# A change to a kernel

A Trainium2 kernel in raw Bass for eight cores. Each change is traced through the code before it is run; then its result is given, and at the end why.

## The inputs

From the reference program:

~~~python
kernel_name = 'mk_conv_seq_d4_conv_nchw192_r4_0d51c8'
~~~

The reference program's inputs, by name, type and shape, before any split over the cores:

~~~text
x: float32 [8, 48, 16, 16]
L0_conv_norm1_g: float32 [48]
L0_conv_norm1_b: float32 [48]
L0_conv_qkv_w: float32 [144, 48]
L0_conv_qkv_b: float32 [144]
L0_conv_proj_w: float32 [48, 48]
L0_conv_proj_b: float32 [48]
L0_conv_rpb_table: float32 [225, 6]
L0_conv_temperature: float32 [6, 1, 1]
L0_conv_norm2_g: float32 [48]
L0_conv_norm2_b: float32 [48]
L0_conv_fc1_w: float32 [192, 48]
L0_conv_fc1_b: float32 [192]
L0_conv_fc2_w: float32 [48, 192]
L0_conv_fc2_b: float32 [48]
L1_conv_gamma: float32 [48]
L1_conv_beta: float32 [48]
L1_conv_w_qkv: float32 [144, 48]
L1_conv_w_dw: float32 [144, 1, 3, 3]
L1_conv_b_dw: float32 [144]
L1_conv_w_proj: float32 [48, 48]
L1_conv_temperature: float32 [8, 1, 1]
L2_conv_x_proj_weight: float32 [4, 38, 48]
L2_conv_dt_projs_weight: float32 [4, 48, 6]
L2_conv_dt_projs_bias: float32 [4, 48]
L2_conv_A_logs: float32 [192, 16]
L2_conv_Ds: float32 [192]
L2_conv_ln_g: float32 [1, 48, 1, 1]
L2_conv_ln_b: float32 [1, 48, 1, 1]
L3_conv_norm1_g: float32 [48]
L3_conv_norm1_b: float32 [48]
L3_conv_w_sed: float32 [16, 48, 48]
L3_conv_proj_w: float32 [48, 48]
L3_conv_proj_b: float32 [48]
L3_conv_norm2_g: float32 [48]
L3_conv_norm2_b: float32 [48]
L3_conv_fc1_w: float32 [48, 192]
L3_conv_fc1_b: float32 [192]
L3_conv_fc2_w: float32 [192, 48]
L3_conv_fc2_b: float32 [48]
~~~

## The kernel

This version passes the check below. Parts that the changes do not touch are left out, as marked.

~~~python
from contextlib import ExitStack
import numpy as np
import concourse.bass as bass
import concourse.mybir as mybir
F32 = mybir.dt.float32
F32R = mybir.dt.float32r
BF16 = mybir.dt.bfloat16
I32 = mybir.dt.int32
ALU = mybir.AluOpType
ACT = mybir.ActivationFunctionType
AX = mybir.AxisListType
CORES = 8
C = 48
SIDE = 16
TOK = SIDE * SIDE
HT = TOK // 2
HB = 64
R = HB + C
# ... lines 19 to 21 left out
WT = WS * WS
# ... lines 23 to 43 left out
NST, RDT, KDIR = 16, 6, 4
DB = 8
EB = C // DB
CB = 2
NCB = EB // CB
NCHUNK = KDIR * NCB
POS = 16
NWIN = TOK // POS
# ... lines 52 to 77 left out
PLACE = {name: (g, *MAPS[g][0][name]) for g, parts in GROUPS.items() for name, _ in parts}
GAMMAS = ("a_g1", "a_g2", "b_g", "c_g", "d_g1", "d_g2")
def build(nc, drams, out):
    ctx = ExitStack()
    with ctx:
        def sb(name, shape, dt=F32):
            return ctx.enter_context(nc.sbuf_tensor(name, shape, dt))
# ... lines 85 to 88 left out
        half_rows = [slice(0, C), slice(HB, HB + C)]
        def w(name, rows=slice(0, R), part=0, n=None):
            g, at, size = PLACE[name]
            n = size if n is None else n
            return tiles[g][rows, at + part * n:at + (part + 1) * n]
# ... lines 94 to 127 left out
        low = sb("low", [128, H0, WT])
# ... lines 129 to 144 left out
        xp = sb("xp", [R, 2, PROWS * SIDE])
# ... lines 146 to 156 left out
        xb = sb("xb", [R, HT])
        xbt = sb("xbt", [R, HT])
        x_dup = sb("x_dup", [R, TOK])
        wdt = sb("wdt", [R, 2, 2, 128])
        wrep = sb("wrep", [R, 4 * KDIR, DB, NST])
        a_col = sb("a_col", [128, KDIR * EB])
        d_sum = sb("d_sum", [R, 1])
        skip = sb("skip", [R, 2 * HB])
# ... lines 165 to 172 stand in the diff
        drive = sb("drive", [128, NB, CB, TOK])
        state = sb("state", [128, NB, CB, TOK])
        weighed = sb("weighed", [128, NB, CB, TOK])
        xc = sb("xc", [R, HT])
        xn3 = sb("xn3", [R, POS, NWIN])
# ... lines 178 to 182 left out
        psum = ctx.enter_context(nc.psum_tensor("psum", [128, 8 * 512], F32))
        bank = [psum[:, i * 512:(i + 1) * 512] for i in range(8)]
        S = {name: sem(name) for name in (
            "first_in norm_in qk_in window_in conv_in step_in scan_in mix_in out_stored idle_set wqk_set a_w1_set d_w1_set centre_set "
            "cd_set fold_mm folded w2_folded biased_copied below_set xnb_set x2b_set x3b_set cent_copied halved_set tmask_set zeroed dropped_set wc_set wrep_set "
            "a_exp a_neg d_sum_set skip_set selr_set qk_mm v_mm qk_squared len_mm len_floor len_root len_root2 len_step qk_united "
            "qk_normed kx_even kx_odd v_copied score_mm biased_mm top_a8 top_cut top_b_first logit_set logit_less row_max "
            "prob_exp prob_T prob_Tc_dve prob_Tc_act av_mm av_rden av_normed o_T o_copied proj_mm x2_set fc1_mm gelu_set fc2_mm l0_out img_dve "
# ... lines 191 to 197 stand in the diff
        class Norm:
            def __init__(self, number, cent, var, width=HT):
                self.at, self.cent, self.var = number + 1, bank[cent][0:R, 0:width], bank[var][0:R, 0:width]
# ... lines 201 to 207 stand in the diff
        def norm_variance(pe, n):
            pe.wait_ge(N["sq"], n.at)
            pe.matmul(n.var, w("avg"), sq[:, n.n], start=True, stop=True).then_inc(N["var"], 1)
# ... lines 211 to 218 left out
        def norm_squares(dve, n, count):
# ... lines 220 to 222 left out
            dve.tensor_tensor(sq[:, n.n], n.cent, cent_sb[:, n.n], ALU.mult).then_inc(N["sq"], 1)
        def norm_vector(dve, n):
            dve.wait_ge(N["root"], n.at)
            dve.tensor_tensor(unit[:, n.n], n.cent, root[:, n.n], ALU.mult).then_inc(N["unit"], 1)
            dve.wait_ge(N["root2"], n.at)
            dve.scalar_tensor_tensor(out=step[:, n.n], in0=n.var, scalar=EPS, in1=root2[:, n.n],
                                     op0=ALU.add, op1=ALU.mult).then_inc(N["step"], 1)
            dve.wait_ge(N["step"], n.at)
            dve.wait_ge(N["unit"], n.at)
            dve.scalar_tensor_tensor(out=scaled[:, n.n], in0=step[:, n.n], scalar=-3.0, in1=unit[:, n.n],
                                     op0=ALU.add, op1=ALU.mult).then_inc(N["scaled"], 1)
            dve.wait_ge(N["scaled"], n.at)
        def norm_out(dve, n, dst, beta):
            norm_vector(dve, n)
            dve.tensor_scalar(dst, scaled[:, n.n], n.gamma, w(beta), ALU.mult, ALU.add).then_inc(N["out"], 1)
# ... lines 238 to 252 left out
        def place_image(half, copy, upper):
            dy, dx = ((1, 1), (1, -1)) [upper] if copy == 0 else ((1, 0), (0, 0))[upper]
            at = (half * WS + dy) * SIDE
            dst = xp[half_rows[upper], copy, at:at + HT].rearrange("p (r w) -> p r w", w=SIDE)
            src = scaled[half_rows[half], 0:HT].rearrange("p (r w) -> p r w", w=SIDE)
            return dst[:, :, max(dx, 0):SIDE + min(dx, 0)], src[:, :, max(-dx, 0):SIDE - max(dx, 0)]
# ... lines 259 to 279 left out
        S2_BANK, NPROB = (1, 2, 3, 5), 4
        NS2 = len(S2_BANK)
        AV1, LESS = 4, 0
# ... lines 283 to 302 stand in the diff
            return ap[:, half * HT:(half + 1) * HT]
        def turned(ap):
            return ap.rearrange("p (r w) -> p w r", w=SIDE)
        BC_BANK = 4
        def by_half(first, at=0):
            return psum[:, first * 512:(first + 2) * 512].rearrange("p (s n) -> p s n", s=2)[:, :, at:at + HT]
        def halves(ap):
# ... lines 310 to 321 stand in the diff
                weighed_i, state_i = halves(weighed_i), halves(state_i)
            return engine.tensor_tensor(weighed_i, state_i, c, ALU.mult)
        def weigh_states(engine, n, c):
            return engine.tensor_tensor(weighed[:, n % NB, :, :], state[:, n % NB, :, :], c.unsqueeze(1).to_broadcast([128, CB, TOK]), ALU.mult)
        def of_parity(src, z, by_column):
            return src.rearrange("p (w z h) -> p z w h", z=2, h=SIDE)[:, z] if by_column else src[:, z::2]
        def y_of_parity(z, by_column):
            y = bank[Y][z * HB:(z + 1) * HB, 0:HT]
            return y.rearrange("p (h w) -> p w h", h=SIDE) if by_column else y
        SIGNS = 7
        MIX_DVE, MIX_ACT, MIX_POOL = ((0, 0), (1, 0)), ((0, 1),), ((1, 1),)
        def place_mix(z, upper):
            dst = xn3[half_rows[upper], :, :].rearrange("p (a b z) n -> p z b a n", a=4, b=2)[:, 1 - z if upper else z]
            return dst, scaled[half_rows[z], 0:HT].rearrange("p (b a n) -> p b a n", b=2, a=4)
# ... lines 336 to 341 left out
        LESS_AT = (0, 1, 2, 3, 0)
        def max_parts(g):
            return [numbers(0)[:, :, slice(*LESS_HEADS[g]), i] for i in range(2)]
        def less_rows(g):
            return slice(LESS_HEADS[g][0] % HG1 * HB, ((LESS_HEADS[g][1] - 1) % HG1 + 1) * HB)
        def less_copy(g):
            rows, at = less_rows(g), LESS_AT[g] * 128
            return q_less[rows, LESS_HEADS[g][0] // HG1, :], bank[LESS][rows, at:at + 128].bitcast(BF16)
        def numbers(side):
            return wide[:, 0:4 * SIDE_AT].rearrange("p (m s h x) -> p m s h x", m=2, s=2, h=H1)[:, :, side, :, NPLACE:NPLACE + 2]
# ... lines 352 to 359 stand in the diff
        IMG_POOL = ((0, 1, 1), (1, 1, 1))
        block = ctx.enter_context(nc.Block())
        @block.sync
        def _(sync):
            for g in ("first", "norm", "qk", "window", "step", "conv", "scan", "mix"):
# ... lines 365 to 369 left out
        def _(pe):
            def keep_clock(products, free, quarters=4):
                for _ in range(products):
                    pe.matmul(bank[free][:, 0:quarters * 128], idle[:, :], idle[:, :].unsqueeze(1).to_broadcast([128, quarters, 128]), start=True, stop=True)
# ... lines 374 to 382 left out
            def shift(beta):
                return w(beta).to_broadcast([R, HT])
# ... lines 385 to 594 left out
            def step_sizes(pair, odd):
                for half in range(2):
                    rows = half_rows[half]
# ... lines 598 to 616 stand in the diff
            pe.wait_ge(S["xbt_set"], 1)
            step_sizes(0, 1)
# ... lines 619 to 648 stand in the diff
                    mm = pe.matmul(y_of_parity(z, d % 2), w("selc", all_rows, q * CB + i, HB), of_parity(weighed[:, n % NB, i, :], z, d % 2),
                                   start=False, stop=n == LAST and i == CB - 1)
                return mm
            def sum_states(n):
                pe.wait_ge(S["weighed_set"], n + 1)
# ... lines 654 to 689 stand in the diff
            keep_clock(1, DL_BANK[0])
            pe.wait_ge(S["weighed_first"], 1)
            sum_block(LAST - 1, 0)
            pe.wait_ge(S["last_weighed"], 1)
            sum_block(LAST, 0)
            pe.wait_ge(S["weighed_set"], LAST)
            sum_block(LAST - 1, 1).then_inc(S["y_mm"], 1)
            pe.wait_ge(S["last_weighed"], 2)
            sum_block(LAST, 1).then_inc(S["y_mm"], 1)
# ... lines 699 to 714 left out
            for to, half_weights in ((bank[5], lambda z: ident[0:R, z * HB:(z + 1) * HB]), (bank[6], lambda z: w("centre2", part=z, n=HB))):
# ... lines 716 to 722 left out
            for jp in SIGNED_ORDER:
                if jp < DVE_JP:
                    pe.wait_ge(S["signed_dve"], jp + 1)
                else:
                    pe.wait_ge(S["signed_pool"], jp - DVE_JP + 1)
# ... lines 728 to 749 left out
        def _(act):
# ... lines 751 to 810 left out
            for half, copy, upper in IMG_ACT:
                dst, src = place_image(half, copy, upper)
                act.activation(dst, src, ACT.Identity, scale=halved[half_rows[half], 2:3], bias=w("b_b", half_rows[half])).then_inc(S["img_act"], 1)
            act.preload_act_table_set("natural_log_exp_and_others")
            def place_high(m):
                act.wait_ge(S["high1"], m + 1)
                act.activation(skewed(m).rearrange("p s h (n d) -> p s h n d", d=D1),
                               by_head(chigh[:, m, :]).unsqueeze(3).to_broadcast([128, 2, H1, 3, D1]), ACT.Copy).then_inc(S["split1"], 1)
            def place_middle(m):
                act.wait_ge(S["res1"], m + 1)
                act.activation(placed(m, 0, QPLACE[1]), by_head(cres[:, m, :])[:, 0].unsqueeze(2).to_broadcast([128, H1, 2, D1]), ACT.Copy).then_inc(S["split2_q"], 1)
# ... lines 822 to 826 left out
            for m in range(2):
                act.activation(v1_cells(m, 0), bank[2 + m][:, 2 * C:QKV].rearrange("p (h d) -> p h d", d=D1), ACT.Copy).then_inc(S["v1_copied"], 1)
            act.wait_ge(S["spread_mm"], 1)
            act.activation(qk_st[:, 0, 1, :], spread(0, 1).bitcast(BF16), ACT.Copy).then_inc(S["spread_first"], 1)
            for hp in range(1, HP1):
                act.wait_ge(S["spread_mm"], hp + 1)
                act.activation(qk_st[:, hp, :, :].rearrange("p s n -> p (s n)"), bank[4 + hp][:, 0:TOK].bitcast(BF16), ACT.Copy).then_inc(S["spread_act"], 1)
            act.wait_ge(S["less_mm"], 1)
            act.activation(q_less[:, 0, :], bank[LESS][:, 0:128].bitcast(BF16), ACT.Copy).then_inc(S["less_first"], 1)
# ... lines 836 to 841 left out
            act.activation(av1[:, :], bank[AV1][:, 0:HT], ACT.Copy).then_inc(S["av1_copied"], 1)
# ... lines 843 to 845 left out
            for half in range(2):
                act.activation(x_dup[half_rows[0], half * HT:(half + 1) * HT], xb[half_rows[half], :], ACT.Copy).then_inc(S["xdup_act"], 1)
            def soft_plus(p):
                act.wait_ge(S["z_mm"], 2 * p + 2)
                act.wait_ge(S["dt_bias_set"], 1)
# ... lines 851 to 879 stand in the diff
                a.then_inc(S["decay_set"], 1)
            soft_plus(0)
# ... lines 882 to 900 stand in the diff
            act.wait_ge(S["zeroed"], NZERO)
            for z, upper in MIX_ACT:
                dst, src = place_mix(z, upper)
                act.activation(dst, src, ACT.Identity, scale=halved[half_rows[z], 4:5], bias=w("d_b1", half_rows[z])).then_inc(S["img_act"], 1)
# ... lines 905 to 914 left out
        def _(dve):
            dve.memset(idle[:, :], 0.0).then_inc(S["idle_set"], 1)
            dve.wait_ge(S["norm_in"], 16)
            dve.tensor_scalar(halved[:, :], w("gammas"), -0.5, None, ALU.mult).then_inc(S["halved_set"], 1)
            norm_out(dve, norm0, xn[:, :], "a_b1")
            dve.wait_ge(S["qk_in"], 16)
            dve.tensor_scalar(tmask[:, :], w("headmask"), w("a_temp"), 0.25, ALU.mult, ALU.mult).then_inc(S["tmask_set"], 1)
# ... lines 922 to 924 left out
            def unite(i):
                t = KEYS_FIRST[i]
                dve.wait_ge(S["len_root"], i + 1)
                dve.tensor_tensor(qk_unit[:, own_cols(t)], bank[2 + 4 * t][0:R, 0:HT], qk_root[:, own_cols(t)], ALU.mult).then_inc(S["qk_united"], 1)
            def step_of_length(i):
# ... lines 930 to 932 left out
                dve.tensor_tensor(qk_step[:, own_cols(t)], qk_len[:, own_cols(t)], qk_root2[:, own_cols(t)], ALU.mult).then_inc(S["len_step"], 1)
            def unit_length(i):
# ... lines 935 to 937 left out
                dve.scalar_tensor_tensor(out=qk_n[:, own_cols(t)], in0=qk_step[:, own_cols(t)], scalar=-3.0, in1=qk_unit[:, own_cols(t)],
                                         op0=ALU.add, op1=ALU.mult).then_inc(S["qk_normed"], 1)
# ... lines 940 to 1000 left out
            dve.tensor_copy(selr[:, :], w("selr")).then_inc(S["selr_set"], 1)
# ... lines 1002 to 1020 left out
            for half, copy, upper in IMG_DVE:
                dst, src = place_image(half, copy, upper)
# ... lines 1023 to 1028 left out
            def split_middle(m):
                dve.wait_ge(S["res1"], m + 1)
                dve.tensor_copy(placed(m, 1, KPLACE[1]), by_head(cres[:, m, :])[:, 1].unsqueeze(2).to_broadcast([128, H1, 2, D1])).then_inc(S["split2_k"], 1)
            def split_low(m):
# ... lines 1033 to 1036 left out
                dve.tensor_tensor(placed(m, 1, KPLACE[2])[:, :, 0, :], rest[:, 1], placed(m, 1, KPLACE[1])[:, :, 0, :], ALU.subtract).then_inc(S["split3"], 1)
# ... lines 1038 to 1062 left out
            dve.tensor_tensor(on1[:, :], av1[0:R, :], rden1[:, :], ALU.mult).then_inc(S["normed1"], 1)
            dve.wait_ge(S["proj1_mm"], 1)
            dve.wait_ge(S["l0_out"], 1)
            dve.tensor_tensor(xb[:, :], bank[7][0:R, 0:HT], xa[:, :], ALU.add).then_inc(S["l1_out"], 1)
            dve.tensor_tensor(xbt[:, :].rearrange("p (w r) -> p w r", w=SIDE), turned(bank[7][0:R, 0:HT]), turned(xa[:, :]), ALU.add).then_inc(S["xbt_set"], 1)
            up, down = half_rows
            dve.wait_ge(S["delta_set"], 1)
# ... lines 1070 to 1120 stand in the diff
                weigh_block(dve, LAST, i, by_half(BC_BANK, HT)).then_inc(S["last_weighed"], 1)
            norm_vector(dve, norm2)
            dve.wait_ge(S["cd_set"], 1)
            dve.tensor_scalar(xc[:, :], scaled[:, 0:HT], norm2.gamma, cd_shift[:, 0:1], ALU.mult, ALU.add).then_inc(N["out"], 1)
            norm_vector(dve, norm3)
            dve.wait_ge(S["mix_in"], 16)
            for z, upper in MIX_DVE:
                dst, src = place_mix(z, upper)
                dve.tensor_scalar(dst, src, halved[half_rows[z], 4:5], w("d_b1", half_rows[z]), ALU.mult, ALU.add).then_inc(S["img_dve"], 1)
# ... lines 1130 to 1133 left out
            for jp in range(DVE_JP):
                dve.tensor_tensor(signed[:, jp, :, :], xn3[:, :, :], bank[SIGNS][0:R, jp * POS:(jp + 1) * POS].unsqueeze(2).to_broadcast([R, POS, NWIN]),
                                  ALU.mult).then_inc(S["signed_dve"], 1)
# ... lines 1137 to 1144 left out
        def _(pool):
            for i, (dst, value) in enumerate(FILLS):
                if i:
                    pool.wait_ge(S["zeroed"], i)
                pool.memset(dst, value).then_inc(S["zeroed"], 1)
# ... lines 1150 to 1152 left out
            pool.tensor_scalar(low[:, :, :], heads(w("a_rpb", all_rows)), 1.0, -TOPK_DROP, ALU.mult, ALU.add).then_inc(S["dropped_set"], 1)
            pool.wait_ge(S["conv_in"], 16)
            pool.tensor_tensor(wt[:, :], w("b_wqkv"), w("b_temp"), ALU.mult).then_inc(S["wc_set"], 1)
            pool.wait_ge(S["wc_set"], 1)
            pool.tensor_tensor(bias_t[:, :], w("b_bias", slice(0, 1)), w("b_temp", slice(0, 1)), ALU.mult).then_inc(S["wc_set"], 1)
            pool.wait_ge(S["wc_set"], 2)
            pool.tensor_tensor(wc[:, :, :], w("b_wdw").rearrange("p (t n) -> p t n", t=NTP), wt[:, :].unsqueeze(1).to_broadcast([R, NTP, QKV]),
                               ALU.mult).then_inc(S["wc_set"], 1)
# ... lines 1161 to 1164 left out
            pool.tensor_copy(wrep[:, :, :, :], w("c_wbc").rearrange("p (d n) -> p d n", n=NST).unsqueeze(2)
                             .to_broadcast([R, 4 * KDIR, DB, NST])).then_inc(S["wrep_set"], 1)
# ... lines 1167 to 1175 left out
            for half, copy, upper in IMG_POOL:
                dst, src = place_image(half, copy, upper)
                if half:
                    pool.wait_ge(S["img_pool"], half)
                pool.tensor_scalar(dst, src, halved[half_rows[half], 2:3], w("b_b", half_rows[half]), ALU.mult, ALU.add).then_inc(S["img_pool"], 1)
            pool.wait_ge(S["img_pool"], 2)
            pool.wait_ge(S["spread_mm"], HP1)
            for g, of in enumerate(LESS_HEADS):
                mine = nmx1[:, :, slice(*of)]
# ... lines 1185 to 1191 left out
                pool.tensor_tensor(max_parts(g)[1], mine, max_parts(g)[0], ALU.subtract).then_inc(S["mx_mid"], 1)
            pool.wait_ge(S["mx_mid"], len(LESS_HEADS))
            pool.wait_ge(S["l1_out"], 1)
            for half in range(2):
                if half:
# ... lines 1197 to 1248 stand in the diff
                    weigh_block(pool, n, 0, c).then_inc(S["weighed_first"], 1)
                    pool.wait_ge(S["weighed_first"], 1)
                    weigh_block(pool, n, 1, c).then_inc(S["weighed_set"], 1)
            pool.wait_ge(S["weighed_set"], LAST)
            pool.wait_ge(S["mix_in"], 16)
            pool.wait_ge(N["scaled"], 5)
            for i, (z, upper) in enumerate(MIX_POOL):
                if i:
                    pool.wait_ge(S["img_pool"], len(IMG_POOL) + i)
                dst, src = place_mix(z, upper)
                pool.tensor_scalar(dst, src, halved[half_rows[z], 4:5], w("d_b1", half_rows[z]), ALU.mult, ALU.add).then_inc(S["img_pool"], 1)
# ... lines 1260 to 1262 left out
            for jp in range(DVE_JP, JP):
                pool.tensor_tensor(signed[:, jp, :, :], xn3[:, :, :], w("sign", part=jp, n=POS).unsqueeze(2).to_broadcast([R, POS, NWIN]),
                                   ALU.mult).then_inc(S["signed_pool"], 1)
def _cd_sign_table(n):
# ... lines 1267 to 1271 left out
    def mult(a, b):
# ... lines 1273 to 1279 left out
def _layouts(v):
# ... lines 1281 to 1285 left out
        for half in range(2):
            put(name)[half * HB:half * HB + C] = np.reshape(value, (C, n))
    def matrix(name, value):
        for half in range(2):
# ... lines 1290 to 1307 left out
    for half in range(2):
# ... lines 1309 to 1311 left out
        for to in (0, HB):
# ... lines 1313 to 1329 left out
        for half in range(2):
# ... lines 1331 to 1339 left out
        for half in range(2):
            put(name)[ONE, half * HB:half * HB + C] = qkvb[t * C:(t + 1) * C]
    column("a_temp", np.repeat(a["temperature"].reshape(H0), D0))
    for half in range(2):
# ... lines 1344 to 1349 left out
    for half in range(2):
# ... lines 1351 to 1360 left out
    for half in range(2):
        rows = slice(half * HB, half * HB + C)
        put("b_wqkv")[rows] = b["w_qkv"].T
        for part, taps in enumerate(TAP_PARTS):
# ... lines 1365 to 1372 left out
        for half in range(2):
# ... lines 1374 to 1378 left out
    for half in range(2):
        for which in range(2):
# ... lines 1381 to 1386 left out
        for half in range(2):
# ... lines 1388 to 1393 left out
def kernel(**inputs):
# ... lines 1395 to 1403 left out
    _, at, n = PLACE["x"]
# ... lines 1405 to 1407 left out
        for half in range(2):
# ... lines 1409 to 1411 left out
    halves = np.stack([r["out"] for r in results])
    y = np.stack([halves[:, 0:C], halves[:, HB:HB + C]], axis=2).reshape(CORES, C, 4, 4, 4, 4)
    return np.ascontiguousarray(y.transpose(0, 1, 4, 2, 5, 3)).reshape(CORES, C, SIDE, SIDE)
~~~

## The check

Each version is built for the chip and then run in the instruction-level simulator with its race detector on. The run must end, and the outputs must be finite and agree with the reference within bounds. A version can fail by a data race, a semaphore race, a deadlock, NaN or inf, wrong values, a read of memory that it has not written, or a refusal by the build. The simulator fills memory that was never written with NaN and refuses most reads of bytes that still belong to an earlier tile.

## Change 1, to the kernel above

~~~diff
--- before.py
+++ after.py
@@ -165,8 +165,8 @@
         selr = sb("selr", [R, EB * 128], F32R)
         delta = sb("delta", [R, 2, TOK])
         du = sb("du", [R, 2, TOK])
-        dl_hl = sb("dl_hl", [R, KDIR, TOK], F32R)
-        du_hl = sb("du_hl", [R, KDIR, TOK], F32R)
+        dl_hl = sb("dl_hl", [R, 2, KDIR // 2, TOK], F32R)
+        du_hl = sb("du_hl", [R, 2, KDIR // 2, TOK], F32R)
         rep = sb("rep", [128, KDIR, 2, TOK])
         NB = 4
         assert CB == 2
@@ -191,7 +191,7 @@
             "img_act img_pool ident_b_set k_ones conv_mm high1 split1 res1 split2_q split2_k split3 spread_mm "
             "spread_first spread_act spread_dve v1_copied s1_mm s1_max mx_hi mx_mid less_mm less_first less_copied s2_mm exp1 av1_mm v1_zeroed v1_ones "
             "av1_copied sums_mm rden1_set normed1 proj1_mm l1_out wd_mm wd_set z_mm xbt_set xdup_act xdup_pool bc_mm b_first c_first bc_copied delta_set du_set "
-            "dl_hi dl_lo_first dl_lo du_hi_first du_hi du_lo_first du_lo dl_rep du_rep dt_bias_set decay_set drive_set state_set weighed_set weighed_first last_weighed y_mm dl_hi_first dl_rep_first b_mm state_first decay_first signed_dve signed_pool "
+            "dl_hi dl_lo du_hi du_lo dl_rep du_rep dt_bias_set decay_set drive_set drive_pool state_set weighed_set weighed_first last_weighed y_mm dl_rep_first du_rep_first b_mm state_first decay_first signed_dve signed_pool "
             "signs_set sed_mm sed_gelu out_set "
         ).split()}
         N = {n: sem(f"norm_{n}") for n in "cent sq var root root2 unit step scaled out".split()}
@@ -201,7 +201,7 @@
                 self.n = slice(0, width)
                 self.gamma = halved[:, number:number + 1]
                 self.centred = (S["y_mm"], NCHUNK) if number == 3 else (N["cent"], number + (number < 3))
-        Y, DL_BANK, DU_BANK = 1, (2, 3, 6), (7, 0)
+        Y, DL_BANK, DU_BANK = 1, (3, 2, 6), (7, 0)
         NDL = len(DL_BANK)
         norm0, norm0b, norm1 = Norm(0, 0, 1), Norm(1, 0, 1), Norm(2, 0, 1)
         norm2, norm3, norm3b = Norm(3, Y, 0), Norm(4, 2, 3), Norm(5, 6, 7)
@@ -283,20 +283,31 @@
         def v1_cells(m, ones):
             first, width, n = ((0, HB + D1, D1), (C, HB + 1, 1))[ones]
             return v1[:, m, first:first + H1 * width].rearrange("p (h x) -> p h x", x=width)[:, :, 0:n]
-        TURN = (0, 1, 3, 2)
+        TURN = ((0, 1), (3, 2))
+        NPAIR = NCHUNK // 2
         def chunk(n):
-            return TURN[n // NCB], n % NCB
+            pair, second = n // 2, n % 2
+            return TURN[pair // NCB][second], pair % NCB
         LAST = NCHUNK - 1
+        POOL_DRIVES = (3, 9)
+        def drive_done(n):
+            if n in POOL_DRIVES:
+                return S["drive_pool"], POOL_DRIVES.index(n) + 1
+            return S["drive_set"], CB + n - sum(k < n for k in POOL_DRIVES)
         def decay_at(n):
             return bank[DL_BANK[n % NDL]]
         def decay_block(n, i):
             return (bank[DL_BANK[2]] if n == 0 and i == 0 else decay_at(n))[:, i * TOK:(i + 1) * TOK]
-        def drive_block(i):
-            return bank[DU_BANK[i]][:, i * TOK:(i + 1) * TOK]
+        def drive_at(n):
+            return bank[DU_BANK[n % 2]]
+        def drive_block(n, i):
+            if n == 0 and i == 1:
+                return bank[Y][:, HT:HT + TOK]
+            return drive_at(n)[:, i * TOK:(i + 1) * TOK]
         def restart_column(n):
-            return TOK - (n // NCB >= 2)
-        def moving_steps(d):
-            return slice(1, TOK) if d < 2 else slice(0, TOK - 1)
+            return TOK - (n // 2 >= NCB)
+        def moving_steps(phase):
+            return slice(0, TOK - 1) if phase else slice(1, TOK)
         def along(ap, half, by_column):
             if by_column:
                 return ap.rearrange("p (w h) -> p w h", w=SIDE)[:, :, half * WS:(half + 1) * WS]
@@ -310,12 +321,16 @@
             return ap.rearrange("p (s n) -> p s n", s=2)
         def column_major(ap):
             return ap.rearrange("p (s w h) -> p w s h", s=2, w=SIDE)
-        def copied_bc(engine_copy, turn, which):
-            d = TURN[turn]
+        def bc_at(d, which):
+            return d % 2 * TOK + which * HT
+        def copied_bc(engine_copy, d, which):
             if d % 2:
                 dst = rep[:, d, which, :].rearrange("p (w s h) -> p s w h", s=2, w=SIDE)
-                return engine_copy(dst, by_half(BC_BANK, which * HT).rearrange("p s (w h) -> p s w h", w=SIDE))
-            return engine_copy(halves(rep[:, d, which, :]), by_half(BC_BANK, which * HT))
+                return engine_copy(dst, by_half(BC_BANK, bc_at(d, which)).rearrange("p s (w h) -> p s w h", w=SIDE))
+            return engine_copy(halves(rep[:, d, which, :]), by_half(BC_BANK, bc_at(d, which)))
+        def drive_in(engine, n):
+            return engine.tensor_tensor(drive[:, n % NB, :, :], drive_at(n).rearrange("p (i n) -> p i n", i=CB),
+                                        rep[:, chunk(n)[0], 0, :].unsqueeze(1).to_broadcast([128, CB, TOK]), ALU.mult)
         def weigh_block(engine, n, i, c):
             weighed_i, state_i = weighed[:, n % NB, i, :], state[:, n % NB, i, :]
             if n == LAST:
@@ -352,8 +367,8 @@
         FILLS = (
             (vj[:, :, :, :, 2 * D0:AVW], 0.0), (vj[0:HB, :, :, :, 2 * D0], 1.0), (vj[HB:128, :, :, :, 2 * D0 + 1], 1.0),
             (on0[:, :], 0.0), (xp[:, :, :], 0.0), (wide[:, :], 0.0), (one_row[:, :], 1.0), (on1[:, :], 0.0),
-            (dl_hl[32:64, :, :].bitcast(F32), 0.0), (du_hl[32:64, :, :].bitcast(F32), 0.0), (xn3[32:64, :, :], 0.0),
-            (x_dup[32:64, :], 0.0), (dl_hl[:, 0:2, 0:1].bitcast(F32), 0.0), (dl_hl[:, 2:4, TOK - 1:TOK].bitcast(F32), 0.0))
+            (xn3[32:64, :, :], 0.0), (x_dup[32:64, :], 0.0),
+            (dl_hl[:, :, 0, 0:1].bitcast(F32), 0.0), (dl_hl[:, :, 1, TOK - 1:TOK].bitcast(F32), 0.0))
         NZERO = len(FILLS)
         IMG_DVE = ((0, 0, 0), (0, 0, 1), (1, 0, 0), (1, 0, 1))
         IMG_ACT = ((0, 1, 0), (1, 1, 0))
@@ -598,19 +613,12 @@
                     mm = pe.matmul(bank[2 * pair + half][odd * HB:(odd + 1) * HB, 0:HT], wdt[rows, half, pair, odd * HB:(odd + 1) * HB],
                                    (xb, xbt)[odd][rows, :], start=True, stop=True)
                 mm.then_inc(S["z_mm"], 1)
-            def replicate_bc(turn, parts=(0, 1)):
-                d = TURN[turn]
-                if turn == 1:
-                    pe.wait_ge(S["b_first"], 1)
-                    pe.wait_ge(S["c_first"], 1)
-                elif turn:
-                    pe.wait_ge(S["bc_copied"], turn - 1)
-                for which in parts:
-                    for half in range(2):
-                        rows = half_rows[half]
-                        mm = pe.matmul(bank[BC_BANK + half][:, which * HT:(which + 1) * HT],
-                                       wrep[rows, (2 * half + which) * KDIR + d, :, :].rearrange("p a n -> p (a n)"), (xb, xbt)[d % 2][rows, :], start=True, stop=True)
-                mm.then_inc(S["bc_mm" if 1 in parts else "b_mm"], 1)
+            def replicate_bc(d, which):
+                for half in range(2):
+                    rows = half_rows[half]
+                    mm = pe.matmul(bank[BC_BANK + half][:, bc_at(d, which):bc_at(d, which) + HT],
+                                   wrep[rows, (2 * half + which) * KDIR + d, :, :].rearrange("p a n -> p (a n)"), (xb, xbt)[d % 2][rows, :], start=True, stop=True)
+                return mm
             keep_clock(2, 6)
             pe.wait_ge(S["l1_out"], 1)
             step_sizes(0, 0)
@@ -619,30 +627,39 @@
             step_sizes(1, 0)
             step_sizes(1, 1)
             pe.wait_ge(S["wrep_set"], 1)
-            replicate_bc(0, (0,))
+            replicate_bc(0, 0).then_inc(S["b_mm"], 1)
+            replicate_bc(1, 0).then_inc(S["b_mm"], 1)
             keep_clock(1, 6)
+            def in_order(d, ap):
+                return column_major(ap) if d % 2 else ap
             def replicate_first(which, i):
-                src, to = ((delta, decay_block(0, i)), (du, drive_block(i)))[which]
-                return pe.matmul(to, w("selr", half_rows[0], i, 128), src[half_rows[0], 0, :], start=True, stop=True)
-            def replicate(n):
-                d, q = chunk(n)
-                for which in range(2):
-                    if n == 1:
-                        pe.wait_ge(S[("dl_lo_first", "du_lo_first")[which]], 1)
-                    elif q == 0:
-                        pe.wait_ge(S[("dl_lo", "du_lo")[which]], n // NCB)
-                    if which:
-                        pe.wait_ge(S["drive_set"], max(n, CB))
-                    elif n == NDL - 1:
-                        pe.wait_ge(S["state_first"], 1)
-                    elif n >= NDL:
-                        pe.wait_ge(S["state_set"], n - NDL + 1)
-                    to = bank[DU_BANK[n % 2]] if which else decay_at(n)
-                    steps_of = (dl_hl, du_hl)[which][:, d, :]
-                    for i in range(CB):
-                        e = q * CB + i
-                        mm = pe.matmul(to[:, i * TOK:(i + 1) * TOK], selr[:, e * 128:(e + 1) * 128], column_major(steps_of) if d % 2 else steps_of, start=True, stop=True)
-                    mm.then_inc(S[("dl_rep", "du_rep")[which]], 1)
+                for n in range(2):
+                    d, _ = chunk(n)
+                    src, to = ((delta, decay_block), (du, drive_block))[which]
+                    mm = pe.matmul(to(n, i), w("selr", half_rows[d % 2], i, 128), in_order(d, src[half_rows[d % 2], 0, :]), start=True, stop=True)
+                return mm
+            def replicate_pair(pair, which):
+                phase, q = pair // NCB, pair % NCB
+                for i in range(CB):
+                    e = q * CB + i
+                    for low in range(2):
+                        for n in (2 * pair, 2 * pair + 1):
+                            d, _ = chunk(n)
+                            rows = half_rows[d % 2]
+                            mm = pe.matmul((decay_at, drive_at)[which](n)[:, i * TOK:(i + 1) * TOK], selr[rows, e * 128:(e + 1) * 128],
+                                           in_order(d, (dl_hl, du_hl)[which][rows, low, phase, :]), start=low == 0, stop=low == 1)
+                return mm
+            def replicate_decays(pair):
+                if pair % NCB < 2:
+                    pe.wait_ge(S["dl_lo"], pair // NCB + 1)
+                pe.wait_ge(S["state_set"], 2 * pair + 1 - NDL + 1)
+                replicate_pair(pair, 0).then_inc(S["dl_rep"], 1)
+            def replicate_drives(pair):
+                if pair % NCB < 2:
+                    pe.wait_ge(S["du_lo"], pair // NCB + 1)
+                pe.wait_ge(*drive_done(2 * pair - 2))
+                pe.wait_ge(*drive_done(2 * pair - 1))
+                replicate_pair(pair, 1).then_inc(S["du_rep"], 1)
             def sum_block(n, i):
                 d, q = chunk(n)
                 for z in range(2):
@@ -654,36 +671,42 @@
                 for i in range(CB):
                     mm = sum_block(n, i)
                 mm.then_inc(S["y_mm"], 1)
-            pe.wait_ge(S["delta_set"], 1)
+            pe.wait_ge(S["delta_set"], 2)
             replicate_first(0, 0).then_inc(S["dl_rep_first"], 1)
             pe.wait_ge(S["du_set"], 1)
-            replicate_first(1, 0).then_inc(S["du_rep"], 1)
-            replicate_first(1, 1).then_inc(S["du_rep"], 1)
-            pe.wait_ge(S["delta_set"], 2)
-            replicate_first(0, 1).then_inc(S["dl_rep"], 1)
+            replicate_first(1, 0).then_inc(S["du_rep_first"], 1)
+            replicate_first(1, 1).then_inc(S["du_rep_first"], 1)
+            replicate_first(0, 1).then_inc(S["dl_rep_first"], 1)
             def keep_clock_beside_y():
                 pe.matmul(bank[Y][:, HT:512], idle[:, :], idle[:, :].unsqueeze(1).to_broadcast([128, 3, 128]), start=False, stop=False)
-            pe.wait_ge(S["selr_set"], 1)
-            replicate(1)
-            pe.wait_ge(S["b_first"], 1)
-            replicate_bc(0, (1,))
+            pe.wait_ge(S["b_first"], 2)
+            replicate_bc(0, 1).then_inc(S["bc_mm"], 1)
+            replicate_bc(1, 1).then_inc(S["bc_mm"], 1)
             pe.wait_ge(S["skip_set"], 1)
+            pe.wait_ge(*drive_done(0))
             for z in range(2):
                 for half in range(2):
                     own = slice(half * HT // 2, (half + 1) * HT // 2)
                     pe.matmul(bank[Y][z * HB:(z + 1) * HB, own], skip[:, half * HB:(half + 1) * HB], xb[:, z::2], start=half == 0, stop=False)
             keep_clock_beside_y()
-            replicate(2)
+            pe.wait_ge(S["selr_set"], 1)
+            replicate_decays(1)
             keep_clock_beside_y()
-            replicate_bc(1)
-            for n in range(1, LAST):
-                if n + 2 < NCHUNK:
-                    replicate(n + 2)
-                    keep_clock_beside_y()
-                if n in (3, 6):
-                    replicate_bc(n // 3 + 1)
-                if n >= 2:
-                    sum_states(n - 2)
+            replicate_drives(1)
+            pe.wait_ge(S["c_first"], 2)
+            for d in TURN[1]:
+                for which in range(2):
+                    mm = replicate_bc(d, which)
+                mm.then_inc(S["bc_mm"], 1)
+            keep_clock_beside_y()
+            for pair in range(2, NPAIR):
+                replicate_drives(pair)
+                keep_clock_beside_y()
+                replicate_decays(pair)
+                keep_clock_beside_y()
+                sum_states(2 * pair - 4)
+                sum_states(2 * pair - 3)
+            sum_states(LAST - 3)
             pe.wait_ge(S["state_set"], LAST - 1)
             keep_clock(2, DL_BANK[0])
             sum_states(LAST - 2)
@@ -851,29 +874,23 @@
                 act.activation(halves(delta[:, p, :]), by_half(2 * p)[0:R], ACT.Softplus, bias=dt_bias[:, p:p + 1]).then_inc(S["delta_set"], 1)
             def act_copy(dst, src):
                 return act.activation(dst, src, ACT.Copy)
-            def copy_bc(turn):
-                act.wait_ge(S["bc_mm"], turn + 1)
-                if TURN[turn] % 2:
-                    copied_bc(act_copy, turn, 1)
-                    copied_bc(act_copy, turn, 0).then_inc(S["bc_copied"], 1)
+            def copy_bc(d):
+                if d % 2:
+                    copied_bc(act_copy, d, 1)
+                    copied_bc(act_copy, d, 0).then_inc(S["bc_copied"], 1)
                 else:
                     both = psum[:, BC_BANK * 512:(BC_BANK + 2) * 512].rearrange("p (s x) -> p s x", s=2)[:, :, 0:TOK]
-                    act_copy(rep[:, TURN[turn], :, :].rearrange("p w (s n) -> p w s n", s=2), both.rearrange("p s (w n) -> p w s n", w=2)).then_inc(S["bc_copied"], 1)
-            def upper_bits(d):
-                rows, steps = half_rows[d % 2], moving_steps(d)
-                act.wait_ge(S["delta_set"], d // 2 + 1)
-                act.activation(dl_hl[rows, d, steps], delta[rows, d // 2, steps], ACT.Copy).then_inc(S["dl_hi"], 1)
-                act.wait_ge(S["du_set"], d // 2 + 1)
-                act.activation(du_hl[rows, d, :], du[rows, d // 2, :], ACT.Copy).then_inc(S["du_hi"], 1)
+                    act_copy(rep[:, d, :, :].rearrange("p w (s n) -> p w s n", s=2), both.rearrange("p s (w n) -> p w s n", w=2)).then_inc(S["bc_copied"], 1)
             def decays(n):
                 d, q = chunk(n)
-                if n:
-                    act.wait_ge(S["dl_rep"], n + 1)
+                if n >= 2:
+                    act.wait_ge(S["dl_rep"], n // 2)
                 at = restart_column(n)
                 for i, part in enumerate((slice(0, min(at, TOK)), slice(max(at + 1 - TOK, 0), TOK))):
+                    if n < 2:
+                        part = slice(0, TOK)
+                        act.wait_ge(S["dl_rep_first"], max(i, n) + 1)
                     e = d * EB + q * CB + i
-                    if n == 0:
-                        act.wait_ge(S[("dl_rep_first", "dl_rep")[i]], 1)
                     a = act.activation(decay_block(n, i)[:, part], decay_block(n, i)[:, part], ACT.Exp, scale=a_col[:, e:e + 1])
                     if n == 0 and i == 0:
                         a.then_inc(S["decay_first"], 1)
@@ -882,19 +899,27 @@
             soft_plus(1)
             act.preload_act_table_set("natural_log_exp_and_others")
             act.wait_ge(S["a_neg"], 1)
-            for n in range(NCHUNK):
+            decays(0)
+            decays(1)
+            for d in TURN[0]:
+                act.wait_ge(S["bc_mm"], d + 1)
+                copied_bc(act_copy, d, 1).then_inc(S["c_first"], 1)
+            decays(2)
+            decays(3)
+            act.activation(dl_hl[:, 0, 1, moving_steps(1)], delta[:, 1, moving_steps(1)], ACT.Copy).then_inc(S["dl_hi"], 1)
+            act.wait_ge(S["du_set"], 2)
+            act.activation(du_hl[:, 0, 1, :], du[:, 1, :], ACT.Copy).then_inc(S["du_hi"], 1)
+            act.wait_ge(S["bc_mm"], KDIR)
+            copy_bc(TURN[1][0])
+            decays(4)
+            decays(5)
+            copy_bc(TURN[1][1])
+            for n in range(6, NCHUNK):
                 decays(n)
-                if n == 1:
-                    act.wait_ge(S["bc_mm"], 1)
-                    copied_bc(act_copy, 0, 1).then_inc(S["c_first"], 1)
-                if n in (3, 5):
-                    upper_bits(TURN[{3: 2, 5: 3}[n]])
-                elif n in (2, 4, 7):
-                    copy_bc(n // 3 + 1)
             act.preload_act_table(ACT.Abs_reciprocal_sqrt)
             norm_scalar(act, norm2)
             act.wait_ge(S["mix_in"], 16)
-            act.wait_ge(S["drive_set"], NCHUNK + CB - 1)
+            act.wait_ge(*drive_done(LAST - 1))
             act.activation(bank[SIGNS][0:R, 0:JP * POS], w("sign"), ACT.Copy).then_inc(S["signs_set"], 1)
             norm_scalar(act, norm3)
             act.wait_ge(N["scaled"], 5)
@@ -1070,51 +1095,55 @@
             dve.wait_ge(S["xdup_pool"], 2)
             dve.wait_ge(S["xdup_act"], 2)
             dve.tensor_tensor(du[:, 0, :], x_dup[:, :], delta[:, 0, :], ALU.mult).then_inc(S["du_set"], 1)
-            dve.wait_ge(S["b_mm"], 1)
-            copied_bc(dve.tensor_copy, 0, 0).then_inc(S["b_first"], 1)
-            dve.wait_ge(S["du_set"], 1)
-            dve.tensor_copy(du_hl[up, 0, :], du[up, 0, :]).then_inc(S["du_hi_first"], 1)
-            def drive_in(n):
+            for d in TURN[0]:
+                dve.wait_ge(S["b_mm"], d + 1)
+                copied_bc(dve.tensor_copy, d, 0).then_inc(S["b_first"], 1)
+            def drive_next(n):
                 d, q = chunk(n)
-                if q == 0:
-                    turn = n // NCB
-                    dve.wait_ge(S["bc_copied" if turn else "b_first"], max(turn, 1))
-                dve.wait_ge(S["du_rep"], n + CB)
+                if n // 2 == NCB:
+                    dve.wait_ge(S["bc_copied"], n % 2 + 1)
+                dve.wait_ge(S["du_rep"], n // 2)
                 if n >= NB:
                     dve.wait_ge(S["state_set"], n - NB + 1)
-                dve.tensor_tensor(drive[:, n % NB, :, :], bank[DU_BANK[n % 2]][:, :].rearrange("p (i n) -> p i n", i=CB),
-                                  rep[:, d, 0, :].unsqueeze(1).to_broadcast([128, CB, TOK]), ALU.mult).then_inc(S["drive_set"], 1)
+                drive_in(dve, n).then_inc(S["drive_set"], 1)
             def scan_block(n, i, way):
                 return dve.tensor_tensor_scan(state[:, n % NB, i, ::way], decay_block(n, i)[:, ::way], drive[:, n % NB, i, ::way], 0.0, ALU.mult, ALU.add)
             def scan(n):
                 d, q = chunk(n)
                 way = -1 if d >= 2 else 1
                 dve.wait_ge(S["decay_set"], n + 1)
-                dve.wait_ge(S["drive_set"], n + CB)
+                dve.wait_ge(*drive_done(n))
                 if n >= NB:
                     dve.wait_ge(S["weighed_set"], n - NB + 1)
                 flat = [t[:, n % NB, :, :].rearrange("p i n -> p (i n)")[:, ::way] for t in (state, drive)]
                 dve.tensor_tensor_scan(flat[0], decay_at(n)[:, 0:CB * TOK][:, ::way], flat[1], 0.0, ALU.mult, ALU.add).then_inc(S["state_set"], 1)
+            up, down = half_rows
             dve.wait_ge(S["b_first"], 1)
             for i in range(CB):
-                dve.wait_ge(S["du_rep"], i + 1)
-                dve.tensor_tensor(drive[:, 0, i, :], drive_block(i), rep[:, 0, 0, :], ALU.mult).then_inc(S["drive_set"], 1)
-            for i in range(CB):
+                dve.wait_ge(S["du_rep_first"], i + 1)
+                dve.tensor_tensor(drive[:, 0, i, :], drive_block(0, i), rep[:, 0, 0, :], ALU.mult).then_inc(S["drive_set"], 1)
                 dve.wait_ge(S[("decay_first", "decay_set")[i]], 1)
                 dve.wait_ge(S["drive_set"], i + 1)
                 scan_block(0, i, 1).then_inc(S[("state_first", "state_set")[i]], 1)
-            for n in (1, 2):
-                drive_in(n)
+            dve.wait_ge(S["b_first"], 2)
+            drive_in(dve, 1).then_inc(S["drive_set"], 1)
+            dve.wait_ge(S["decay_set"], 2)
+            dve.wait_ge(*drive_done(1))
+            scan_block(1, 0, 1).then_inc(S["state_first"], 1)
+            scan_block(1, 1, 1).then_inc(S["state_set"], 1)
+            for n in range(2, NCHUNK, 2):
+                for k in (n, n + 1):
+                    if k not in POOL_DRIVES:
+                        drive_next(k)
                 scan(n)
-            drive_in(3)
-            for n in range(3, LAST):
-                drive_in(n + 1)
-                scan(n)
+                if n + 1 < LAST:
+                    scan(n + 1)
             dve.wait_ge(S["decay_set"], NCHUNK)
-            dve.wait_ge(S["drive_set"], NCHUNK + CB - 1)
+            dve.wait_ge(*drive_done(LAST))
             dve.wait_ge(S["weighed_set"], NCHUNK - NB)
             dve.wait_ge(S["y_mm"], NCHUNK - NB)
             dve.wait_ge(S["bc_mm"], KDIR)
+            dve.wait_ge(S["bc_copied"], 2)
             for i in range(CB):
                 scan_block(LAST, i, -1).then_inc(S["state_set"], 1)
                 dve.wait_ge(S["state_set"], NCHUNK + i)
@@ -1197,52 +1226,47 @@
                     pool.wait_ge(S["xdup_pool"], 1)
                 pool.tensor_copy(x_dup[half_rows[1], half * HT:(half + 1) * HT].rearrange("p (w r) -> p w r", w=SIDE), turned(xb[half_rows[half], :])).then_inc(S["xdup_pool"], 1)
             pool.wait_ge(S["xdup_pool"], 2)
-            def lower_bits(turn):
-                d = TURN[turn]
-                rows, other, steps = half_rows[d % 2], half_rows[1 - d % 2], moving_steps(d)
-                if turn == 1:
-                    pool.wait_ge(S["dl_hi_first"], 2)
-                else:
-                    pool.wait_ge(S["dl_hi"], turn - 1)
-                pool.tensor_tensor(dl_hl[other, d, steps], delta[rows, d // 2, steps], dl_hl[rows, d, steps].bitcast(F32), ALU.subtract).then_inc(S["dl_lo"], 1)
-                pool.wait_ge(S["dl_lo"], turn)
-                if turn == 1:
-                    pool.wait_ge(S["du_hi_first"], 2)
-                else:
-                    pool.wait_ge(S["du_hi"], turn - 1)
-                pool.tensor_tensor(du_hl[other, d, :], du[rows, d // 2, :], du_hl[rows, d, :].bitcast(F32), ALU.subtract).then_inc(S["du_lo"], 1)
-            up, down = half_rows
-            steps = moving_steps(0)
+            def lower_bits(phase):
+                steps = moving_steps(phase)
+                pool.wait_ge(S["dl_hi"], phase + 1)
+                pool.tensor_tensor(dl_hl[:, 1, phase, steps], delta[:, phase, steps], dl_hl[:, 0, phase, steps].bitcast(F32), ALU.subtract).then_inc(S["dl_lo"], 1)
+                pool.wait_ge(S["dl_lo"], phase + 1)
+                pool.wait_ge(S["du_hi"], phase + 1)
+                pool.tensor_tensor(du_hl[:, 1, phase, :], du[:, phase, :], du_hl[:, 0, phase, :].bitcast(F32), ALU.subtract).then_inc(S["du_lo"], 1)
+                pool.wait_ge(S["du_lo"], phase + 1)
             pool.wait_ge(S["delta_set"], 1)
-            pool.tensor_copy(dl_hl[up, 0, steps], delta[up, 0, steps]).then_inc(S["dl_hi_first"], 1)
-            pool.wait_ge(S["dl_hi_first"], 1)
-            pool.tensor_tensor(dl_hl[down, 0, steps], delta[up, 0, steps], dl_hl[up, 0, steps].bitcast(F32), ALU.subtract).then_inc(S["dl_lo_first"], 1)
-            pool.wait_ge(S["dl_lo_first"], 1)
-            pool.wait_ge(S["du_hi_first"], 1)
-            pool.tensor_tensor(du_hl[down, 0, :], du[up, 0, :], du_hl[up, 0, :].bitcast(F32), ALU.subtract).then_inc(S["du_lo_first"], 1)
-            pool.wait_ge(S["du_lo_first"], 1)
-            pool.tensor_copy(dl_hl[down, 1, moving_steps(1)], delta[down, 0, moving_steps(1)]).then_inc(S["dl_hi_first"], 1)
-            pool.wait_ge(S["dl_hi_first"], 2)
-            pool.tensor_copy(du_hl[down, 1, :], du[down, 0, :]).then_inc(S["du_hi_first"], 1)
-            lower_bits(1)
-            pool.wait_ge(S["du_lo"], 1)
+            pool.tensor_copy(dl_hl[:, 0, 0, moving_steps(0)], delta[:, 0, moving_steps(0)]).then_inc(S["dl_hi"], 1)
+            pool.wait_ge(S["dl_hi"], 1)
+            pool.wait_ge(S["du_set"], 1)
+            pool.tensor_copy(du_hl[:, 0, 0, :], du[:, 0, :]).then_inc(S["du_hi"], 1)
+            lower_bits(0)
             pool.wait_ge(S["delta_set"], 2)
             pool.wait_ge(S["xdup_act"], 2)
             pool.tensor_tensor(du[:, 1, :], x_dup[:, :], delta[:, 1, :], ALU.mult).then_inc(S["du_set"], 1)
             pool.wait_ge(S["du_set"], 2)
             for n in range(LAST):
-                if n in (2, 5):
-                    turn = n // NCB + 2
+                if n + 2 in POOL_DRIVES:
                     pool.wait_ge(S["weighed_set"], n)
-                    lower_bits(turn)
-                    pool.wait_ge(S["du_lo"], turn)
+                    if (n + 2) // 2 == NCB:
+                        pool.wait_ge(S["bc_copied"], n % 2 + 1)
+                    pool.wait_ge(S["b_first"], 2)
+                    pool.wait_ge(S["du_rep"], (n + 2) // 2)
+                    if n + 2 >= NB:
+                        pool.wait_ge(S["state_set"], n + 2 - NB + 1)
+                    drive_in(pool, n + 2).then_inc(S["drive_pool"], 1)
+                    pool.wait_ge(*drive_done(n + 2))
+                if n == 2:
+                    pool.wait_ge(S["weighed_set"], n)
+                    lower_bits(1)
                 pool.wait_ge(S["state_set"], n + 1)
-                if n % NCB == 0:
-                    turn = n // NCB
-                    pool.wait_ge(S["bc_copied" if turn else "c_first"], max(turn, 1))
+                d, _ = chunk(n)
+                if n // 2 < NCB:
+                    pool.wait_ge(S["c_first"], d + 1)
+                else:
+                    pool.wait_ge(S["bc_copied"], n % 2 + 1)
                 if n >= NB:
                     pool.wait_ge(S["y_mm"], n - NB + 1)
-                c = rep[:, TURN[n // NCB], 1, :]
+                c = rep[:, d, 1, :]
                 if n < LAST - 1:
                     weigh_states(pool, n, c).then_inc(S["weighed_set"], 1)
                 else:
~~~

### Trace

1. The diff, hunk by hunk.
 - `dl_hl` and `du_hl` change from `[R, KDIR, TOK]` to `[R, 2, KDIR // 2, TOK]`, both F32R.
 - Semaphores: `dl_hi_first`, `dl_lo_first`, `du_hi_first`, `du_lo_first` go; `drive_pool` and `du_rep_first` arrive.
 - `DL_BANK` becomes (3, 2, 6); `DU_BANK` stays (7, 0).
 - `TURN` is nested, `chunk` interleaves two directions, and `POOL_DRIVES = (3, 9)`, `drive_done`, `drive_at` and a new `drive_block` arrive.
 - `bc_at`, `copied_bc` by direction, and `drive_in(engine, n)`.
 - `FILLS` loses the rows 32:64 fills of the two split buffers and has new edge fills.
 - PE: `replicate_bc`, `replicate_first`, `replicate_pair`, `replicate_decays`, `replicate_drives` and a new main loop.
 - ACT: `decays`, `copy_bc`, upper bits for phase 1.
 - DVE: `drive_next`, the opening scans and the loop.
 - Pool: `lower_bits(phase)`, and drives for the chunks in `POOL_DRIVES`.

2. Sizes and chunk order. EB = 48 // 8 = 6, CB = 2, NCB = 3, NCHUNK = 12, LAST = 11, NPAIR = 6. Chunks 0 and 1 give directions 0 and 1 with q 0; chunks 4 and 5 give q 2; chunk 6 gives TURN[1][0] = 3 with q 0; chunk 11 gives direction 2 with q 2. All twelve (direction, q) pairs occur once. The split buffers hold 2·2·256 elements per partition, the same 1024 as before, so space does not grow there.

3. Do `drive_done` values match the increments? DVE makes CB = 2 increments for chunk 0, then one for each chunk outside (3, 9). drive_done(0) gives 2, drive_done(1) gives 3, drive_done(2) gives 4, drive_done(4) gives 2 + 4 − 1 = 5, drive_done(11) gives 2 + 11 − 2 = 11. DVE's total is 2 + 9 = 11. drive_done(3) is `drive_pool` 1 and drive_done(9) is `drive_pool` 2, and Pool increments it twice. The counts close.

4. The first PSUM places. `replicate_first(0, 0)` writes decay_block(0, 0) = bank 6 columns 0:256 and decay_block(1, 0) = bank 2 columns 0:256. `replicate_first(1, 0)` writes bank 7 and bank 0 columns 0:256; the (1, 1) call writes bank Y = 1 columns 256:512 and bank 0 columns 256:512. The (0, 1) call writes bank 3 and bank 2, columns 256:512. Banks 2 and 3 hold z for pair 1, which soft_plus(1) reads; `pe.wait_ge(S["delta_set"], 2)` stands ahead of these writes. Bank 1 holds z of pair 0, covered by the same wait. That closes the overwrite question for the start.

5. Can ACT's exponent of chunk 1 start too early? For n = 1 the threshold `max(i, n) + 1` is 2 for both blocks, so both matmuls of the second call have completed. For n = 0, i = 0 waits 1 and i = 1 waits 2. The last matmul of each call carries the increment, and the Trainium skill, on TensorE, states that matmuls complete in program order. Closed.

6. The new Pool instruction needs its operands checked. The helper is:
 `return engine.tensor_tensor(drive[:, n % NB, :, :], drive_at(n).rearrange("p (i n) -> p i n", i=CB), rep[:, chunk(n)[0], 0, :]...`
 The output `drive` is SBUF and `rep` is SBUF. The middle operand is `drive_at(n)`, that is `bank[DU_BANK[n % 2]]`, and `bank` is cut from `nc.psum_tensor("psum", ...)`. For n = 3 this is `bank[0]`; for n = 9 it is `bank[0]` again. Both are PSUM.

7. Does Pool really receive the call? The Pool loop has `if n + 2 in POOL_DRIVES`, which holds at n = 1 (chunk 3) and n = 7 (chunk 9). There it issues `drive_in(pool, n + 2).then_inc(S["drive_pool"], 1)`. No branch of `drive_in` swaps the PSUM operand for an SBUF copy, and DVE skips these chunks by `if k not in POOL_DRIVES`. So two GpSimd `tensor_tensor` instructions name PSUM bank 0 as an input on every build.

8. Is that operand legal? The Trainium skill's page on PSUM says GpSimd has no PSUM read or write port, and that a GpSimd op with a PSUM operand fails the compiler back end's verifier with "GPSIMD Instructions cannot access PSUM". The surrounding code agrees: for the sign products DVE takes `bank[SIGNS]`, while Pool takes `w("sign", part=jp, n=POS)` from SBUF. Every other Pool operand in the changed lines is SBUF, among them `delta`, `du`, `dl_hl`, `du_hl`, `state`, `rep`, `x_dup`. The suspicion therefore does not close; it ends in a refusal of these two instructions.

9. Remaining places, briefly: the dropped fills. The `dl_hl[32:64]` and `du_hl[32:64]` zeros are gone. Matmuls now read `rows = half_rows[d % 2]`, 0:48 or 64:112, so rows 48:64 of the split buffers are not contracted. The copies do run over all R rows of `delta` and `du`; `delta` is written on 0:R by soft_plus, and `x_dup[32:64]` is filled. What the z banks hold in rows 48:64 depends on `wdt`, whose `odd * HB:(odd + 1) * HB` columns span 64 outputs; its writer is in left-out lines.

10. Edge columns of `dl_hl`: phase 0 copies 1:256 and column 0 is zeroed across both hi and lo; phase 1 copies 0:255 and column 255 is zeroed. Every column read by `replicate_pair` has a writer. `NZERO` waits sit in left-out lines, so ordering of the fills cannot be fully shown, though Pool writes them first in its own queue.

11. Could the schedule lock up around chunk 3? At n = 1 Pool waits `weighed_set` 1, which it produced itself, then `b_first` 2 and `du_rep` 1. PE raises `du_rep` in replicate_drives(1), after `dl_lo` 1, `state_set` 1, `du_lo` 1, drive_done(0) and drive_done(1). Pool does lower_bits(0) before its loop, and DVE makes chunks 0 and 1 without Pool. Nothing there waits on chunk 3. At n = 7, `du_rep` 4 is due from replicate_drives(4), which needs drive_done(7), made by DVE, and `state_set` 6 is earlier work. No cycle appears here.

12. Weighing. Steps 3, 4, 5 and 11 close. Step 9 leaves only an unseen writer, no shown fault. Steps 6 to 8 give a fault that is certain and precedes any run: GpSimd is handed PSUM bank 0 for chunks 3 and 9. The forecast is that the build should refuse the kernel before the simulator can judge values or races.

Verdict before the run: the build refuses it (chance of passing: 3 in 100).

### Result

The version was refused by the build.

~~~text
ValueError: I-1411 (InstTensorTensor): ins[0], tensor 'psum', is in PSUM, which the Pool engine (nc.gpsimd) cannot read or write, and the compiler refuses it. Issue this instruction on nc.vector or nc.scalar, or give it a tensor in SBUF
  line 1426, in kernel: build(nc, drams, out)
  line 1173, in build: @block.gpsimd
  line 1256, in _: drive_in(pool, n + 2).then_inc(S["drive_pool"], 1)
  line 332, in drive_in: return engine.tensor_tensor(drive[:, n % NB, :, :], drive_at(n).rearrange("p (i n) -> p i n", i=CB),
~~~

## Trying a fix

Step 6 of the trace found this. The refused I-1411 is `drive_in(pool, n + 2)`, whose ins[0], tensor `psum`, is `drive_at(n)`. `POOL_DRIVES = (3, 9)` set it off. With an empty tuple DVE issues both multiplies, and `drive_done` recounts itself; no other printed Pool operand is in PSUM.

~~~diff
--- before.py
+++ after.py
@@ -290,5 +290,5 @@
             return TURN[pair // NCB][second], pair % NCB
         LAST = NCHUNK - 1
-        POOL_DRIVES = (3, 9)
+        POOL_DRIVES = ()
         def drive_done(n):
             if n in POOL_DRIVES:
~~~

Pool no longer names PSUM. DVE makes 2 + 11 = 13 increments of `drive_set`, and `drive_done(11)` is 2 + 11 = 13; chunk 3 then waits for `du_rep` 1, which does not depend on it. `drive_pool` stays unused. The refusal hid every later check: BC banks 4 and 5 may be read at `b_mm` 1 or `bc_mm` 1 while PE writes other columns there. A pass is likelier than not. Chance of passing: 76 in 100.

The patched version failed with a data race.

~~~text
PsumBankConflict: PSUM bank conflict (core 0): DVE READ(psum) and the earlier PE WRITE(psum) both use PSUM bank 4, partitions 0-31, and nothing orders them: the earlier instruction is PE instruction #246 and engine DVE is only synchronized with PE instructions through #245. Two engines may not access one 2048-byte PSUM bank within the same 32-partition quadrant at the same time, reads included and whether or not their bytes overlap (here partitions 0-127 on PE and 0-127 on DVE): the bank is one single-ported RAM per partition and the hardware does not arbitrate. On trn2 the NEFF runs to completion and NRT reports TRAINIUM_NC_ERROR_TYPE_PSUM_COLLISION (NRT_EXEC_COMPLETED_WITH_ERR, code 1004), a colliding read can return corrupted data and a colliding Activation or DVE write is mostly dropped; measured for every pairing of a PE write, an Activation read or write and a DVE read or write in one block, clean across quadrants and across banks. Order the two with a semaphore wait, or put them on different banks. (neuron-cc's scheduler fences such pairs, in a pass concourse does not run; Til
~~~

### A second try, on top of the first

The first fault is gone: the build accepts the kernel, and a fault that the refusal hid now shows. Bank 4 is BC_BANK. PE issues `replicate_bc(0, 0)`, then `replicate_bc(1, 0)` with no wait between them. #245 and #246 are likely the last matmul of the first call and the first of the second. The new DVE loop waits for `b_mm` only to `d + 1`; at d = 0 it reads banks 4 and 5 while the second call may write other columns there. The old order had `b_first` between. The repair orders the read after both calls, so DVE waits for 2, which holds up no PE instruction. The same slip stands in ACT's C loop: `bc_mm` 1 orders nothing against `replicate_bc(1, 1)`. It gets 2 as well. The message is cut after "Til".

~~~diff
--- before.py
+++ after.py
@@ -903,5 +903,5 @@
             decays(1)
             for d in TURN[0]:
-                act.wait_ge(S["bc_mm"], d + 1)
+                act.wait_ge(S["bc_mm"], 2)
                 copied_bc(act_copy, d, 1).then_inc(S["c_first"], 1)
             decays(2)
@@ -1097,5 +1097,5 @@
             dve.tensor_tensor(du[:, 0, :], x_dup[:, :], delta[:, 0, :], ALU.mult).then_inc(S["du_set"], 1)
             for d in TURN[0]:
-                dve.wait_ge(S["b_mm"], d + 1)
+                dve.wait_ge(S["b_mm"], 2)
                 copied_bc(dve.tensor_copy, d, 0).then_inc(S["b_first"], 1)
             def drive_next(n):
~~~

Both counts are reached without the waiting loops: `b_mm` 2 needs nothing from `b_first`, and `bc_mm` 2 follows `b_first` 2 but precedes the PE wait for `c_first` 2. No cycle arises. PE's later writes to banks 4 and 5 come after both copy loops. The decay and drive banks are guarded by `state_set` and `drive_done`. The remaining risk is a bank conflict or a value error in left-out lines, such as the norms after the scan. Chance of passing: 83 in 100.

The patched version passed the check.

The runs confirm both faults: the refusal went with `POOL_DRIVES = ()`, the conflict with the two waits. The patch cures both for the check; it was not run on a chip. The ACT wait was never tested alone. Given up are Pool's drives for chunks 3 and 9, any overlap of DVE's first B copy with `replicate_bc(1, 0)`, and any overlap of ACT's first C copy with `replicate_bc(1, 1)`. The Pool branch and `drive_pool` are now dead and could go.

## Why change 1 failed

Two rules decide. Pool cannot read or write PSUM: the build's message states it, and the Trainium skill's PSUM page agrees that GpSimd has no PSUM ports. Before the change these lines were safe because DVE, which can read PSUM, issued the drive product of each chunk.

The hidden fault falls under the bank rule, in the conflict message and on the same PSUM page: two engines may not use one bank in one 32-partition quadrant at the same time, whether or not their bytes overlap. Placing the two directions at different columns by `bc_at` keeps their results apart, but it does not order a read of the bank against a write. Before the change PE waited for `b_first` before it wrote C beside B, and for `c_first` before the next direction. The change put two calls in a row with no such wait, while the readers still counted them one at a time.

On a chip. The build refuses this version, so no program exists and nothing reaches a chip.

The trace in hindsight. Steps 6 to 8 decided it, by the reported cause and at the reported call. Step 4 is false in one place: `drive_block(0, 1)` is `bank[Y][:, HT:HT + TOK]` and HT is 128, so the (1, 1) call writes bank 1 columns 128:384, not 256:512. The wait on `delta_set` 2 covers that write too, so its conclusion does not change. The recounts hold: DVE makes 2 + 9 = 11 `drive_set` increments in this version, and `drive_done(4)` is 5. The orderings in steps 4, 5 and 11 were not run in this version; the patched version passed with DVE making chunks 3 and 9, so Pool's own waits for them stay untested. Steps 9 and 10 rested partly on left-out lines, for the writer of `wdt` and the waits on `zeroed`; the patched version leaves those split buffers and fills unchanged and passed. The trace did not examine the waits on `b_mm` and `bc_mm` at `d + 1`, and so missed the second fault: the run of the first patch showed the one on `b_mm` to be at fault, while the one on `bc_mm` was never reported.

To carry over. When a change moves a compute instruction to GpSimd, directly or through a helper that takes the engine as an argument, resolve every operand back to its allocation and check that none is cut from the PSUM tensor. When it packs more results into one PSUM bank, check that each reader on another engine is ordered against every write to that bank in the same 32-partition quadrants, not only against the writes to the columns it reads.
